# A change to a kernel

A Trainium2 kernel in raw Bass. Each change is traced through the code before it is run; then its result is given, and at the end why.

## The inputs

From the reference program:

~~~python
kernel_name = 'mk_prb_d2_jaxref_r8_5f08c1'
~~~

The reference program's inputs, by name, type and shape:

~~~text
L0_attn_x: float32 [1, 2048, 256]
L0_attn_Wqk: float32 [256, 256]
L0_attn_bqk: float32 [256]
L0_attn_Wv: float32 [256, 256]
L0_attn_bv: float32 [256]
L0_attn_Wu: float32 [256, 256]
L0_attn_bu: float32 [256]
L0_attn_Wo: float32 [256, 256]
L0_attn_bo: float32 [256]
L0_attn_ln_g: float32 [256]
L0_attn_ln_b: float32 [256]
L0_ffn_router_weight: float32 [8, 256]
L0_ffn_sh_gate: float32 [1024, 256]
L0_ffn_sh_up: float32 [1024, 256]
L0_ffn_sh_down: float32 [256, 1024]
L0_ffn_r_gate: float32 [128, 256]
L0_ffn_r_up: float32 [128, 256]
L0_ffn_r_down: float32 [256, 128]
L1_attn_W_q: float32 [256, 256]
L1_attn_W_dkv: float32 [64, 256]
L1_attn_W_uk: float32 [256, 64]
L1_attn_W_uv: float32 [256, 64]
L1_attn_W_o_w: float32 [256, 256]
L1_attn_W_o_b: float32 [256]
L1_ffn_gate_w: float32 [704, 256]
L1_ffn_up_w: float32 [704, 256]
L1_ffn_down_w: float32 [256, 704]
L1_ffn_gate_s: float32 [704]
L1_ffn_up_s: float32 [704]
L1_ffn_down_s: float32 [256]
~~~

## The kernel

This version passes the check below. Parts that the changes do not touch are left out, as marked.

~~~python
from contextlib import ExitStack
import concourse.bass as bass
from concourse import mybir
F32 = mybir.dt.float32
F32R = mybir.dt.float32r
BF16 = mybir.dt.bfloat16
ALU = mybir.AluOpType
ACT = mybir.ActivationFunctionType
AX_X = mybir.AxisListType.X
P = 128
T = 2048
D = 256
HEADS = 16
DH = D // HEADS
BLK = 512
NB = T // BLK
TPB = BLK // P
KD = D // P
INTER = 1024
MS = INTER // P
M0 = MS + 1
NR = 8
LAT = 64
M1 = 6
EPS = 1e-5
PAIRS = HEADS // 2
STACK = 3 * DH
QK_SCALE = 1.0 / DH ** 0.5
HI, LO = 0, 1
PASSES = ((HI, HI), (HI, LO), (LO, HI))
NEG = -1e30
RIGHT = "right"
LEADS, LAG = (8, 10, 12, 16), 3
STAGED = 16 * 6
NSTK = 4
RAW1 = KD * 512 + KD * 264 + KD * D + 2 * KD * M0 * P + M0 * D
RAW2 = KD * D + KD * 2 * LAT + 2 * D + 2 * KD * M1 * P + M1 * D + KD * D
def tally(plan, signals):
    count, table = {}, {}
    for step in plan:
        for name, n in signals[step[0]]:
            count[name] = count.get(name, 0) + n
            table[name, step] = count[name]
    return table
def stage1_plan():
    plan = [("ln", 0), ("w", 0), ("w", 1), ("T", 0, 0), ("T", 0, 1), ("wp", 2), ("proj", 0), ("w", 3), ("proj", 1),
            ("proj", 2), ("w", 4), ("proj", 3), ("w", 5), ("xb", 0)]
    for b in range(NB):
        for i in range(TPB):
            if b and i:
                plan.append(("proj", TPB * b + i))
            plan += [("ffn", b, 2 * i), ("ffn", b, 2 * i + 1)]
            if i == 1 and b + 1 < NB:
                plan += [("ln", b + 1), ("xb", b + 1)]
        if b + 1 < NB:
            plan += [("T", b + 1, 0), ("ffn", b, MS), ("comb", b), ("kv", b), ("T", b + 1, 1)]
            plan += [("proj", TPB * (b + 1))]
            plan += [("down", TPB * b + i) for i in range(TPB)]
    b = NB - 1
    plan.remove(("ffn", b, 2 * TPB - 1))
    plan += [("kv", b), ("qT", 0, 0), ("ffn", b, 2 * TPB - 1), ("kvx",), ("qT", 0, 1), ("ffn", b, MS), ("comb", b)]
    plan += [("out", 0, 0), ("out", 0, 1)] + [("down", TPB * b + i) for i in range(3)]
    plan += [("oT", 0, 0), ("down", T // P - 1), ("oT", 0, 1), ("wo", 0, 0), ("wo", 0, 1), ("ln2", 0), ("into2",)]
    return plan
SIGNALS1 = {
    "into2": [("ones_set", 2), ("vv_set", 2)], "into3": [("slot_zero", 5)], "spare": [("slot_zero", 5)],
    "w": [("w_hi", 1), ("w_lo", 1)],
    "wp": [("w_hi", 1), ("wp_lo", 1)],
    "ln": [("stats", TPB), ("aggr", TPB), ("vareps", 1), ("rstd", 1), ("ln_done", TPB)],
    "xb": [("xb_done", 1)],
    "T": [("T_done", 1), ("T_hi", 1), ("T_lo", 1)],
    "proj": [("proj_done", 1), ("z_done", 2), ("top_done", 1), ("zrelu", 1), ("act_z", 2), ("q_done", 1), ("zt", 1), ("quv", 2)],
    "ffn": [("gu_done", 1), ("tanh_done", 1), ("w_done", 1), ("h_raw", 1), ("h_hi", 1), ("h_lo", 1)],
    "kv": [("kv_done", 1)],
    "comb": [("gap", 1), ("egap", 1), ("comb_step", 3)],
    "down": [("down_done", 1), ("routed", 1), ("res_done", 1)],
}
def stage2_plan():
    def chain(b):
        return {"qT": [("qT", b, 0)], "qT'": [("qT", b, 1)], "out": [("out", b, 0)], "out'": [("out", b, 1)],
                "oT": [("oT", b, 0)], "oT'": [("oT", b, 1)], "wo": [("wo", b, 0)],
                "wo'": [("wo", b, 1), ("ln2", b), ("xb2", b)], "xT": [("xT", b, 0)], "xT'": [("xT", b, 1)]}
    plan = [("xb2", 0), ("xT", 0, 0), ("w2", 0), ("xT", 0, 1), ("w2", 1), ("w2", 2), ("w2", 3), ("w2s",), ("w2p", 5), ("w2", 4)]
    for b in range(NB):
        nxt = chain(b + 1) if b + 1 < NB else dict.fromkeys(chain(0), [])
        plan += [("q", b, 0)] + nxt["qT"]
        if b == 0:
            plan += [("w2d",), ("w2", 6), ("w2p", 7)]
        plan += [("f1", b, 0), ("q", b, 1), ("st", b, 0)] + nxt["qT'"]
        plan += [("f1", b, 1), ("c", b)] + nxt["out"] + nxt["out'"]
        plan += [("f1", b, 2), ("v", b, 0), ("f1", b, 3), ("k", b, 0)] + nxt["oT"] + [("f1", b, 4), ("k", b, 1)]
        plan += [("st", b, 1)] + nxt["oT'"] + [("f1", b, 5)] + nxt["wo"] + nxt["wo'"] + [("v", b, 1)]
        if b == NB - 2:
            plan += [("spare",), ("ld", 0, 0), ("ld", 0, 1)]
        plan += [("d1", b, 0)]
        plan += nxt["xT"] + [("d1", b, 1)] + nxt["xT'"]
    return plan
SIGNALS2 = {
    "w2": [("w2_hi", 1), ("w2_lo", 1)],
    "w2p": [("w2_hi", 1), ("w2p_lo", 1)],
    "w2s": [("scaled", 2)],
    "w2d": [("down_scaled", 1)],
    "kvx": [("kv_raw", 1), ("kv_hi", 1), ("kv_lo", 1), ("ln_halved", 2)],
    "qT": [("T2_done", 1), ("T2_hi", 1), ("T2_lo", 1)],
    "oT": [("T2_done", 1), ("T2_hi", 1), ("T2_lo", 1)],
    "xT": [("T2_done", 1), ("T2_hi", 1), ("T2_lo", 1)],
    "out": [("nat_done", 1), ("o_stats", 2), ("o_aggr", 2), ("o_eps", 1), ("o_rstd", 1), ("o_centred", 1),
            ("o_norm", 2), ("o_gate", 1), ("nat_free", 1)],
    "wo": [("nat_done", 1), ("nat_free", 1)],
    "ln2": [("stats2", TPB), ("aggr2", TPB), ("vareps2", 1), ("rstd2", 1), ("ln2_done", TPB)],
    "xb2": [("xb2_done", 1)],
    "q": [("col_done", 1), ("col_hi", 1), ("col_lo", 1)],
# ... lines 113 to 119 left out
def stage3_plan():
    steps = [(j, p) for j in range(NB) for p in range(PAIRS)]
    maxima, ends, begins, turn = [], [], [], []
    for n, s in enumerate(steps):
        begins.append(len(maxima))
        if n < NSTK:
            maxima.append(("ld", *s))
        for n, unit in enumerate((i, c, e) for i in range(TPB) for c in range(s[0] + 1) for e in range(2)):
            maxima.append(("mx", *s, *unit))
            if n == 3:
                maxima += turn
        turn = [("mt", *s)]
        maxima.append(("mr", *s))
        ends.append(len(maxima) + 6)
    maxima += turn
    plan, done, products, extras = [], 0, [], []
    for n, s in enumerate(steps):
        count = TPB * (s[0] + 1)
        for kt in range(count):
            after = ends[n + 1] - ends[n] if n + 1 < len(steps) else 0
            goal = min(len(maxima), ends[n] + LEADS[s[0]] + kt * after // count)
            if n + NSTK < len(steps):
                goal = min(goal, begins[n + NSTK])
            goal = max(done, goal)
            half = max((done + goal) // 2, min(goal, ends[n]))
            plan += maxima[done:half]
            plan.append(("sxd" if kt >= TPB * s[0] else "sx", *s, kt))
            if kt == count - 1 and n + NSTK < len(steps):
                plan.append(("ld", *steps[n + NSTK]))
            plan += maxima[half:goal]
            done = goal
            products.append(("pv", *s, kt))
            if len(products) > LAG:
                step = products.pop(0)
                plan.append(step)
                if step[3] == TPB * (step[1] + 1) - 1:
                    plan.append(("cx", *step[1:3]))
                    extras.append(("ct", *step[1:3]))
                    if step[2] == PAIRS - 1:
                        extras += [(kind, step[1], i) for i in range(TPB) for kind in ("fa", "fb")]
                elif extras:
                    plan.append(extras.pop(0))
    plan += products + extras
    plan += [("cx", *steps[-1]), ("ct", *steps[-1]), ("fa", NB - 1, 0)]
    for i in range(TPB):
        plan += [("fa", NB - 1, i + 1)] * (i + 1 < TPB) + [("fz", NB - 1, i)]
    return plan
def whole_plan():
    plan2, plan3 = stage2_plan(), stage3_plan()
    loads = [s for s in plan3 if s[0] == "ld" and s[1] == 0 and s[2] < NSTK]
    first = [("sxd", 0, 0, kt) for kt in range(TPB)]
    plan3 = [s for s in plan3 if s not in loads + first]
    cut = plan3.index(("mx", 0, 2, 0, 0, 0))
    head, plan3 = plan3[:cut], plan3[cut:]
    b = NB - 1
    take = lambda n: [head.pop(0) for _ in range(min(n, len(head)))]
    HOOKS = [("q", b, 1), ("f1", b, 0), ("f1", b, 1), ("f1", b, 2), ("c", b), ("v", b, 0), ("f1", b, 3), ("k", b, 0),
             ("f1", b, 4), ("k", b, 1), ("f1", b, 5), ("v", b, 1)]
    plan = []
    for s in plan2:
        if s == ("d1", b, 1):
            plan.append(first[0])
        plan.append(s)
        if s in HOOKS:
            plan += take(2)
        if s == ("v", b, 1):
            plan += take(len(head))
    return stage1_plan() + plan + [("into3",)] + loads[2:] + first[1:] + plan3
SIGNALS3 = {
    "ld": [],
    "mx": [("mx_done", 1), ("mx_red", 1)],
    "mr": [("m_all", 1)],
    "mt": [("m_turned", 1), ("m_neg", 1)],
    "sx": [("s_done", 1), ("p_exp", 1)],
    "sxd": [("s_done", 1), ("p_exp", 1), ("p_masked", 1)],
    "pv": [("pv_done", 1)],
    "cx": [("cx_out", 1)],
    "ct": [("cx_turned", 1), ("cx_rden", 1), ("cx_norm", 2)],
    "fa": [("fin_turned", 1), ("fin_hi", 1), ("fin_lo", 1)],
    "fb": [("fin_done", 1), ("fin_sum", 1)],
    "fz": [("fin_done", 1), ("fin_sum", 1)],
}
def build(nc, A, out):
    plan3 = stage3_plan()
    plan = whole_plan()
    at = tally(plan, {**SIGNALS1, **SIGNALS2, **SIGNALS3})
    def before(step, kinds, n=1):
        where = plan.index(step) if step else len(plan)
        for s in reversed(plan[:where]):
            if s[0] in kinds:
                n -= 1
                if n == 0:
                    return s
        return None
    ctx = ExitStack()
    with ctx:
        def sb(name, shape, dt=F32, scope=ctx, side=None):
            return scope.enter_context(nc.sbuf_tensor(name, shape, dt, side=side))
# ... lines 218 to 243 left out
        bo0 = sb("bo0", [P, D], F32, s1)
        xT1 = sb("xT1", [P, 2, KD, BLK], F32R, s1)
        z = sb("z", [P, 2, 776], F32, s1)
        zr = sb("zr", [P, 2, D], F32, s1)
        ez = sb("ez", [P, 2, D], F32, s1)
        tz = sb("tz", [P, 2, 2 * D], F32, s1)
        vn = sb("vn", [P, 2, TPB, D], F32, s1)
        tg1 = sb("tg1", [P, 2, BLK], F32, s1)
        hr1 = sb("hr1", [P, 2, BLK], F32, s1)
        raw1 = sb("raw1", [P, RAW1], F32, raw_scope)
        raw_scope.close()
        hT1 = sb("hT1", [P, 2, M0, BLK], F32R, s1)
        top = sb("top", [P, T // P, 8], F32, s1)
        gate = sb("gate", [P, 4, T // P], F32, s1)
# ... lines 258 to 274 left out
        bo1 = sb("bo1", [P, D], F32, s2)
        xT2 = sb("xT2", [P, 2, KD, BLK], F32R, s2)
        cT = sb("cT", [P, 2, BLK], F32R, s2)
        tg2 = sb("tg2", [P, 2, BLK], F32, s2)
        hr2 = sb("hr2", [P, 2, BLK], F32, s2)
        raw2 = sb("raw2", [P, RAW2], F32, raw2_scope)
        raw2_scope.close()
        qks = sb("qks", [P, 2, 2, BLK], F32R, s2)
        hT2 = sb("hT2", [P, 2, M1, BLK], F32R, s2)
        s2.close()
        s12.close()
        early = ExitStack()
        ks01 = sb("ks01", [P, 2, T], F32R, early, RIGHT)
        qs02 = sb("qs02", [P, 3, 2, BLK], F32R, early, RIGHT)
        cmask = sb("cmask", [P, BLK], F32, early, RIGHT)
        junk = sb("junk", [P, 2, BLK], BF16, early, RIGHT)
        mT = sb("mT", [2 * TPB, 2, P], F32R, early, RIGHT)
        mxp = sb("mxp", [P, 2, 2 * TPB, NB], F32, early, RIGHT)
        mall = sb("mall", [P, 2, 2 * TPB], F32, early, RIGHT)
        pr = sb("pr", [P, 4, 2, BLK], F32, early, RIGHT)
        ks23 = sb("ks23", [P, 2, T], F32R, s23)
        qs3 = sb("qs3", [P, 2, BLK], F32R, s23)
        ks = [ks01[:, 0, :], ks01[:, 1, :], ks23[:, 0, :], ks23[:, 1, :]]
        qs = [qs02[:, 0], qs02[:, 1], qs02[:, 2], qs3[:]]
        cxT = sb("cxT", [P, 2, 2 * P], F32, s23)
        rden = sb("rden", [P, 2, 2, 4], F32, s23)
        cx = sb("cx", [P, 2, TPB, D], F32, s23)
        fT = sb("fT", [P, 2, 2, KD, P], F32R, s23)
        yo = sb("yo", [P, 2, D], F32, s23)
        s23.close()
        early.close()
        bank = [ctx.enter_context(nc.psum_tensor(f"bank{i}", [P, 512], F32)) for i in range(4)]
        pairA = ctx.enter_context(nc.psum_tensor("pairA", [P, 2, 512], F32))
        pairB = ctx.enter_context(nc.psum_tensor("pairB", [P, 2, 512], F32))
        gu = [pairA, pairB]
        scr_q = nc.dram_tensor("scr_q", [HEADS, STACK + 1, T], F32, kind="Internal").ap()
        scr_k = nc.dram_tensor("scr_k", [HEADS, STACK + 1, T], F32, kind="Internal").ap()
        names = {n for sig in (SIGNALS1, SIGNALS2, SIGNALS3) for v in sig.values() for n, _ in v}
        names |= {"x_first", "x_rest", "z_bias_in", "qv_in", "gate_up_in", "down_in", "const_in", "mhalf_set",
                  "small2_in", "large2_in", "vec2_in", "ones_set", "ones_stored", "vv_set", "cmask_in", "ident_in", "slot_zero"}
        names |= {f"staged{b}{which}" for b in range(NB) for which in range(2)}
        names |= {f"stack_in{i}" for i in range(NSTK)} | {f"{n}{i}" for n in ("m_row", "fin_stored") for i in range(2)}
        S = {n: ctx.enter_context(nc.semaphore(n)) for n in sorted(names)}
        def wait(eng, name, step):
            eng.wait_ge(S[name], at[name, step])
        def wait_stacks(eng, j, p):
            s = j * PAIRS + p
            eng.wait_ge(S[f"stack_in{s % NSTK}"], 64 * (s // NSTK + 1))
        def wait_row(eng, s):
            eng.wait_ge(S[f"m_row{s % 2}"], 32 * (s // 2 + 1))
        def last(kind):
            return before(None, (kind,))
        def stage1_over(eng):
            for name, kinds in (("down_done", "down"), ("kv_done", "kv"), ("res_done", "down"), ("h_hi", "ffn"),
                                ("h_lo", "ffn"), ("act_z", "proj"), ("quv", "proj"), ("q_done", "proj"), ("egap", "comb")):
                wait(eng, name, last(kinds))
        def stage2_over(eng):
            for name, kinds in (("nat_done", "d1"), ("nat_free", "d1"), ("col_lo", "k"), ("T2_hi", "xT"), ("T2_lo", "xT"),
                                ("h2_hi", "f1"), ("h2_lo", "f1"), ("o_gate", "out")):
                wait(eng, name, last(kinds))
            for which in range(2):
                eng.wait_ge(S[f"staged{NB - 1}{which}"], STAGED)
        def product(pe, out, lhsT, rhs, n, start=True, stop=True):
            steps = [(k, a, b) for k in range(n) for a, b in PASSES]
            for i, (k, a, b) in enumerate(steps):
                mm = pe.matmul(out, lhsT(a, k), rhs(b, k), start=start and i == 0, stop=stop and i == len(steps) - 1)
            return mm
        def tiles(i, w=P):
            return slice(i * w, (i + 1) * w)
        def landing(raw, shapes):
            at, views = 0, []
            for k, n in shapes:
                views.append(raw[:, at:at + k * n].rearrange("p (k n) -> p k n", k=k))
                at += k * n
            return views
        split1 = [wqv, wur, wg, wup, wdn, wo0]
        raw1v = landing(raw1, [(t.shape[2], t.shape[3]) for t in split1])
# ... lines 352 to 358 left out
        def halves2(i):
            if i in (2, 3):
                return raw2v[i][0:LAT, 0, :], split2[i][:, HI, :], split2[i][:, LO, :]
            return raw2v[i], split2[i][:, HI], split2[i][:, LO]
        bank_kv, bank_T, bank_n = bank[0], bank[1], bank[2:4]
# ... lines 364 to 367 left out
        turn_of = {"down": "down_done", "mx": "mx_done", "fz": "fin_done"}
        def nat_bank(step):
            return None if step[0] == "proj" else (at[turn_of.get(step[0], "nat_done"), step] - 1) % 2
        nat_users = {}
        holder = [None, None]
        for s in plan:
            if s[0] in nat_free:
                mine = (0, 1) if nat_bank(s) is None else (nat_bank(s),)
                nat_users[s] = [h for i, h in enumerate(holder) if i in mine and h]
                for i in mine:
                    holder[i] = s
        def wait_nat(pe, step):
            for user in nat_users[step]:
                wait(pe, nat_free[user[0]], user)
        def wait_shared(pe, step):
            prev = before(step, tuple(shared_free))
            if prev:
                wait(pe, shared_free[prev[0]], prev)
        block = ctx.enter_context(nc.Block())
        @block.sync
        def _(sp):
# ... lines 389 to 402 left out
            for i in range(8):
                to = raw2v[i][0:LAT, 0, :] if i in (2, 3) else raw2v[i]
                source = A[source2[i]] if i in (2, 3) else A[source2[i]].rearrange("(k p) n -> p k n", p=P)
                sp.dma_start(to, source).then_inc(S[arrived2[i][0]], 16)
            sp.dma_start(gs1[:], A["gate_s1"]).then_inc(S["vec2_in"], 16)
            sp.dma_start(us1[:], A["up_s1"]).then_inc(S["vec2_in"], 16)
            sp.dma_start(ds1[:], A["down_s1"].partition_broadcast(P)).then_inc(S["vec2_in"], 16)
            sp.dma_start(bo1[:], A["b_o1"].partition_broadcast(P)).then_inc(S["vec2_in"], 16)
            sp.wait_ge(S["ones_set"], 2)
            for c in range(T // P):
                sp.dma_start(scr_k[:, STACK, tiles(c)], ones_row[:, 1, :]).then_inc(S["ones_stored"], 16)
                sp.dma_start(scr_q[:, STACK, tiles(c)], ones_row[:, 0, :]).then_inc(S["ones_stored"], 16)
            out_v = out.rearrange("(n p) d -> p n d", p=P)
            for step in plan:
                if step[0] == "st":
                    _, b, which = step
                    wait(sp, "col_lo", (("q", "k")[which], b, 1))
                    scratch, parts = ((scr_q, (HI, HI, LO)), (scr_k, (HI, LO, HI)))[which]
                    for hf in range(2):
                        for r, part in enumerate(parts):
                            sp.dma_start(scratch[hf * 8:(hf + 1) * 8, tiles(r, DH), tiles(b, BLK)],
                                         qks[:, part, hf, :].bitcast(F32)).then_inc(S[f"staged{b}{which}"], 16)
                elif step[0] == "ld":
                    _, j, p = step
                    s = j * PAIRS + p
                    if p == 0:
                        for which in range(2):
                            sp.wait_ge(S[f"staged{j}{which}"], STAGED)
                    if s == 0:
                        sp.wait_ge(S["ones_stored"], 2 * 16 * (T // P))
                        wait(sp, "o_gate", last("out"))
                        sp.dma_start(cmask[:], A["causal"]).then_inc(S["cmask_in"], 16)
                    if s < NSTK:
                        sp.wait_ge(S["slot_zero"], (2, 4, 6, 10)[s])
                    else:
                        jj, pp = divmod(s - NSTK, PAIRS)
                        wait(sp, "s_done", ("sxd", jj, pp, TPB * (jj + 1) - 1))
                    for e in range(2):
                        sp.dma_start(ks[s % NSTK][64 * e:64 * e + STACK + 1, 0:(j + 1) * BLK].bitcast(F32),
                                     scr_k[2 * p + e, :, 0:(j + 1) * BLK]).then_inc(S[f"stack_in{s % NSTK}"], 16)
                        sp.dma_start(qs[s % NSTK][64 * e:64 * e + STACK + 1, e, :].bitcast(F32),
                                     scr_q[2 * p + e, :, tiles(j, BLK)]).then_inc(S[f"stack_in{s % NSTK}"], 16)
                elif step[0] == "mt":
                    _, j, p = step
                    s = j * PAIRS + p
                    wait(sp, "m_neg", step)
                    for e in range(2):
                        sp.dma_start(qs[s % NSTK][64 * e + STACK:64 * e + STACK + 1, e, :].bitcast(F32),
                                     mT[TPB * e:TPB * (e + 1), s % 2, :].bitcast(F32)).then_inc(S[f"m_row{s % 2}"], 16)
                elif step[0] in ("fb", "fz"):
                    _, j, i = step
                    wait(sp, "fin_sum", step)
                    sp.dma_start(out_v[:, TPB * j + i, :], yo[:, i % 2, :]).then_inc(S[f"fin_stored{i % 2}"], 16)
            for parity in range(2):
                sp.wait_ge(S[f"fin_stored{parity}"], 16 * (T // P // 2))
        @block.tensor
        def _(pe):
            def turn(psum, src, i):
                return pe.transpose(psum, src, ident[:])
            pe.wait_ge(S["ident_in"], 16)
            scores = 0
            for step in plan:
                kind = step[0]
                if kind == "into2":
                    stage1_over(pe)
                elif kind == "into3":
                    stage2_over(pe)
                    wait(pe, "w2p_lo", ("w2p", 7))
                elif kind == "T":
# ... lines 472 to 474 left out
                    for i in range(TPB):
                        mm = turn(bank_T[:, tiles(i)], xn1[:, i, tiles(k)], i)
                    mm.then_inc(S["T_done"], 1)
                elif kind == "proj":
                    n = step[1]
# ... lines 480 to 484 left out
                    lhs = lambda a, k: xT1[:, a, k, tiles(i)]
                    product(pe, bank_n[0][:], lhs, lambda a, k: wqv[:, a, k, :], KD)
                    product(pe, bank_n[1][:, 0:264], lhs, lambda a, k: wur[:, a, k, :], KD).then_inc(S["proj_done"], 1)
                elif kind == "ffn":
                    _, b, m = step
# ... lines 490 to 495 left out
                    rhs = lambda a, k: xT1[:, a, k, :]
                    product(pe, gu[f % 2][:, 0, :], lambda a, k: wg[:, a, k, tiles(m)], rhs, KD)
                    product(pe, gu[f % 2][:, 1, :], lambda a, k: wup[:, a, k, tiles(m)], rhs, KD).then_inc(S["gu_done"], 1)
                elif kind == "kv":
                    b = step[1]
                    for i in range(TPB):
# ... lines 502 to 504 left out
                        for hf in range(2):
                            mm = pe.matmul(bank_kv[:, tiles(hf)], qn[:, n, tiles(hf)], vn[:, b % 2, i, tiles(hf)],
                                           start=(n == 0 and hf == 0), stop=(n == T // P - 1), skip_group_check=True)
                    mm.then_inc(S["kv_done"], 1)
                elif kind == "down":
                    n = step[1]
# ... lines 511 to 519 left out
                elif kind in ("qT", "oT", "xT"):
# ... lines 521 to 526 left out
                    for i in range(TPB):
                        src = qn[:, TPB * b + i, tiles(k)] if kind == "qT" else on[:, i, tiles(k)]
                        mm = turn(bank_T[:, tiles(i)], src, i)
                    mm.then_inc(S["T2_done"], 1)
                elif kind in ("out", "wo", "v", "d1"):
                    _, b, pair = step
# ... lines 533 to 546 left out
                    for t in range(2):
                        i = 2 * pair + t
                        lhs = lambda a, k: qT2[:, a, k, tiles(i)]
                        if kind == "out":
                            for hf in range(2):
                                mm = product(pe, o[:, t * D + hf * P:t * D + hf * P + P],
                                             lambda a, k: qT2[:, a, hf, tiles(i)], lambda a, k: kvb[:, a, hf, :], 1)
                        elif kind == "wo":
                            mm = product(pe, o[:, tiles(t, D)], lhs, lambda a, k: wo0[:, a, k, :], KD)
                        elif kind == "v":
                            mm = product(pe, o[:, tiles(t, D)], lambda a, k: cT[0:LAT, a, tiles(i)],
                                         lambda a, k: wv1[:, a, :], 1)
                        else:
                            mm = product(pe, o[:, tiles(t, D)], lambda a, m: hT2[:, a, m, tiles(i)],
                                         lambda a, m: wd1[:, a, m, :], M1)
                    mm.then_inc(S["nat_done"], 1)
                elif kind in ("q", "c", "k"):
                    b = step[1]
                    prev = before(step, ("q", "c", "k"))
                    if prev:
                        wait(pe, "col_lo", prev)
                    else:
                        wait(pe, "kv_raw", ("kvx",))
                    rhs = lambda a, k: xT2[:, a, k, :]
                    if kind == "q":
                        wait(pe, "T2_lo", ("xT", b, 1))
                        wait(pe, "w2_lo", ("w2", 0))
                        mm = product(pe, bank[0][:], lambda a, k: wq1[:, a, k, tiles(step[2])], rhs, KD)
                    elif kind == "c":
                        wait(pe, "w2_lo", ("w2", 1))
                        mm = product(pe, bank[0][:], lambda a, k: wc1[:, a, k, :], rhs, KD)
                    else:
                        wait(pe, "col_lo", ("c", b))
                        wait(pe, "w2_lo", ("w2", 2))
                        mm = product(pe, bank[0][:], lambda a, k: wk1[:, a, tiles(step[2])],
                                     lambda a, k: cT[0:LAT, a, :], 1)
                    mm.then_inc(S["col_done"], 1)
                elif kind == "f1":
                    _, b, m = step
                    f = b * M1 + m
                    if f == 0:
                        wait(pe, "w2_lo", ("w2", 4))
                        wait(pe, "w2p_lo", ("w2p", 5))
                    if f >= 2:
                        wait(pe, "h2_raw", ("f1", *divmod(f - 2, M1)))
                    rhs = lambda a, k: xT2[:, a, k, :]
                    product(pe, gu[f % 2][:, 0, :], lambda a, k: wg1[:, a, k, tiles(m)], rhs, KD)
                    product(pe, gu[f % 2][:, 1, :], lambda a, k: wu1[:, a, k, tiles(m)], rhs, KD)\
                        .then_inc(S["gu2_done"], 1)
                elif kind == "mx":
                    _, j, p, i, c, e = step
                    slot = (j * PAIRS + p) % NSTK
                    wait_stacks(pe, j, p)
                    w = BLK if c < j else (i + 1) * P
                    wait_nat(pe, step)
                    pe.matmul(bank_n[nat_bank(step)][:, 0:w], qs[slot][:, e, tiles(i)], ks[slot][:, c * BLK:c * BLK + w],
                              start=True, stop=True).then_inc(S["mx_done"], 1)
                elif kind == "mt":
                    _, j, p = step
                    wait(pe, "m_all", ("mr", j, p))
                    wait_shared(pe, step)
                    pe.transpose(bank[1][0:2 * TPB, 0:P], mall[:, (j * PAIRS + p) % 2, :], ident[:])\
                        .then_inc(S["m_turned"], 1)
                elif kind in ("sx", "sxd"):
                    _, j, p, kt = step
                    slot = (j * PAIRS + p) % NSTK
                    off = max(0, kt - TPB * j) * P
                    wait_row(pe, j * PAIRS + p)
                    if scores >= 2:
                        pe.wait_ge(S["p_exp"], scores - 1)
                    else:
                        wait(pe, "h2_raw", last("f1"))
                    for e in range(2):
                        mm = pe.matmul(gu[scores % 2][:, e, off:], ks[slot][:, tiles(kt)], qs[slot][:, e, off:],
                                       start=True, stop=True)
                    mm.then_inc(S["s_done"], 1)
                    scores += 1
                elif kind == "pv":
                    _, j, p, kt = step
                    own = ("sxd" if kt >= TPB * j else "sx", j, p, kt)
                    g = at["s_done", own] - 1
                    off = max(0, kt - TPB * j) * P
                    wait(pe, "p_masked" if own[0] == "sxd" else "p_exp", own)
                    if kt == 0 and (j or p):
                        wait(pe, "cx_out", before(step, ("cx",)))
                    elif kt == 0:
                        wait(pe, "col_lo", last("k"))
                        wait(pe, "nat_free", last("v"))
                    todo = [(e, hf) for hf in range(2) for e in range(2) if off < (hf + 1) * 2 * P]
                    for e, hf in todo:
                        lo = max(off, hf * 2 * P)
                        c = 2 * e + hf
                        mm = pe.matmul(bank[0][32 * c:32 * c + 32, lo - hf * 2 * P:2 * P], vv[:, kt, 2 * p + e, :],
                                       pr[:, g % 4, e, lo:(hf + 1) * 2 * P], start=(kt == 0),
                                       stop=(kt == TPB * j + 2 * hf + 1))
                    mm.then_inc(S["pv_done"], 1)
                elif kind == "ct":
                    _, j, p = step
                    wait(pe, "cx_out", ("cx", j, p))
                    wait_shared(pe, step)
                    for t in range(2):
                        mm = pe.transpose(bank[1][:, tiles(t)], cxT[:, p % 2, tiles(t)], ident[:])
                    mm.then_inc(S["cx_turned"], 1)
                elif kind == "fa":
                    _, j, i = step
                    wait(pe, "cx_norm", ("ct", j, PAIRS - 1))
                    wait_shared(pe, step)
                    for k in range(KD):
                        mm = pe.transpose(bank[1][:, tiles(k)], cx[:, j % 2, i, tiles(k)], ident[:])
                    mm.then_inc(S["fin_turned"], 1)
                elif kind in ("fb", "fz"):
                    _, j, i = step
                    wait(pe, "fin_lo", ("fa", j, i))
                    if kind == "fb":
                        wait_shared(pe, step)
                    else:
                        wait_nat(pe, step)
                    o = bank[1] if kind == "fb" else bank_n[nat_bank(step)]
                    product(pe, o[:, 0:D], lambda a, k: fT[:, i % 2, a, k, :], lambda a, k: wo1[:, a, k, :], KD)\
                        .then_inc(S["fin_done"], 1)
        @block.scalar
        def _(act):
            for step in plan:
                kind = step[0]
                if kind == "into2":
                    stage1_over(act)
                elif kind == "into3":
                    stage2_over(act)
                elif kind in ("w", "wp"):
# ... lines 676 to 692 left out
                elif kind == "ffn":
# ... lines 694 to 696 left out
                    if f >= 2:
                        wait(act, "h_raw", ("ffn", *divmod(f - 2, M0)))
                    act.activation(tg1[:, f % 2, :], gu[f % 2][:, 0, :], ACT.Tanh, scale=0.5).then_inc(S["tanh_done"], 1)
                    wait(act, "h_raw", step)
                    if f == 0:
# ... lines 702 to 777 left out
                elif kind == "cx":
# ... lines 779 to 781 left out
                    if s >= 2:
                        wait(act, "cx_turned", ("ct", *divmod(s - 2, PAIRS)))
                    act.activation(cxT[:, p % 2, :], bank[0][:, 0:2 * P], ACT.Copy).then_inc(S["cx_out"], 1)
                elif kind == "fa":
# ... lines 786 to 793 left out
        def _(dve):
# ... lines 795 to 826 left out
            def low(out, raw, hi, sem, scale=1.0):
                if scale == 1.0:
                    dve.tensor_tensor(out, raw, hi, ALU.subtract).then_inc(S[sem], 1)
                else:
                    dve.scalar_tensor_tensor(out, raw, scale, hi, ALU.mult, ALU.subtract).then_inc(S[sem], 1)
            for step in plan:
# ... lines 833 to 856 left out
                elif kind == "proj":
# ... lines 858 to 861 left out
                    if n >= 2:
                        wait(dve, "quv", ("proj", n - 2))
                        wait(dve, "q_done", ("proj", n - 2))
                    dve.tensor_tensor(z[:, n % 2, 0:512], bank_n[0][:], bias_z[:, 0:512], ALU.add).then_inc(S["z_done"], 1)
                    dve.tensor_tensor(z[:, n % 2, 512:776], bank_n[1][:, 0:264], bias_z[:, 512:776], ALU.add)\
                        .then_inc(S["z_done"], 1)
# ... lines 868 to 942 left out
                elif kind == "out":
# ... lines 944 to 947 left out
                    if prev:
                        wait(dve, "nat_free", prev)
                    wait(dve, *(("T2_done", ("xT", b - 1, 1)) if b else ("T_done", last("T"))))
                    wait(dve, "ln_halved", ("kvx",))
                    normalise_gain(lambda t: o[:, tiles(t, D)], lambda t: on[:, 2 * pair + t, :], lng[:], lnb[:], 2,
                                   ("o_stats", "o_aggr", "o_eps", "o_rstd", ["o_centred", "nat_free"], "o_norm"),
                                   {n: at[n, step] for n in ("o_stats", "o_aggr", "o_rstd", "o_centred", "nat_free")})
                elif kind == "wo" or kind == "d1":
# ... lines 956 to 958 left out
                    wait(dve, "nat_done", step)
                    wait(dve, *(("xb2_done", ("xb2", b)) if kind == "d1" else ("res_done", ("down", TPB * b + TPB - 1))))
                    dve.tensor_tensor(x[:, n:n + 2, :], o[:].rearrange("p (t d) -> p t d", t=2), x[:, n:n + 2, :], ALU.add)\
                        .then_inc(S["nat_free"], 1)
# ... lines 963 to 978 left out
                elif kind == "v":
# ... lines 980 to 982 left out
                    wait(dve, "nat_done", step)
                    dve.wait_ge(S["vv_set"], 2)
                    dve.tensor_copy(vv[:, n:n + 2, :, 0:DH], o[:].rearrange("p (t h d) -> p t h d", t=2, h=HEADS))\
                        .then_inc(S["nat_free"], 1)
# ... lines 987 to 997 left out
                elif kind == "mx":
# ... lines 999 to 1006 left out
                    if c < j:
                        dve.tensor_reduce(to, scores[:], AX_X, ALU.max).then_inc(S["mx_red"], 1)
                    else:
                        w = (i + 1) * P
                        if units >= 2:
                            dve.wait_ge(S["mx_red"], units - 1)
                        dve.tensor_tensor_reduce(junk[:, units % 2, 0:w], scores[:, 0:w], cmask[:, BLK - w:], 1.0, 0.0,
                                                 ALU.add, ALU.max, to).then_inc(S["mx_red"], 1)
                elif kind == "mr":
                    _, j, p = step
                    s = j * PAIRS + p
                    wait(dve, "mx_red", ("mx", j, p, TPB - 1, j, 1))
                    if s >= 2:
                        wait(dve, "m_turned", ("mt", *divmod(s - 2, PAIRS)))
                    dve.tensor_reduce(mall[:, s % 2, :], mxp[:, s % 2, :, 0:j + 1], AX_X, ALU.max).then_inc(S["m_all"], 1)
                elif kind == "ct":
# ... lines 1023 to 1042 left out
                elif kind in ("fb", "fz"):
# ... lines 1044 to 1046 left out
                    if n >= 2:
                        dve.wait_ge(S[f"fin_stored{i % 2}"], 16 * (n // 2))
                    o = bank[1] if kind == "fb" else bank_n[nat_bank(step)]
                    dve.tensor_tensor(yo[:, i % 2, :], o[:, 0:D], x[:, n, :], ALU.add).then_inc(S["fin_sum"], 1)
        @block.gpsimd
        def _(pool):
            pool.memset(mhalf[:], -0.5).then_inc(S["mhalf_set"], 1)
            pool.wait_ge(S["mhalf_set"], 1)
            def power(which, count, sem_in, value, sem_out):
                pool.wait_ge(S[sem_in], value)
                pool.tensor_tensor(rstd[:, which, 0:count], veps[:, which, 0:count], mhalf[:, 0:count], ALU.pow)\
                    .then_inc(S[sem_out], 1)
            for step in plan:
                kind = step[0]
                if kind == "into2":
                    stage1_over(pool)
                    pool.memset(ones_row[:, 0], 0.0).then_inc(S["ones_set"], 1)
                    pool.memset(ones_row[:, 1], 1.0).then_inc(S["ones_set"], 1)
                    pool.memset(vv[:, :, :, DH + 1:], 0.0).then_inc(S["vv_set"], 1)
                    pool.memset(vv[:, :, :, DH], 1.0).then_inc(S["vv_set"], 1)
                elif kind == "spare":
                    wait(pool, "T2_done", ("qT", NB - 1, 1))
                    wait(pool, "o_gate", last("out"))
                    for slot in range(2):
                        pool.memset(ks[slot].bitcast(F32), 0.0).then_inc(S["slot_zero"], 1)
                        pool.memset(qs[slot].bitcast(F32), 0.0).then_inc(S["slot_zero"], 1)
                    pool.memset(qs[2].bitcast(F32), 0.0).then_inc(S["slot_zero"], 1)
                elif kind == "into3":
                    stage2_over(pool)
                    for columns in (slice(0, BLK), slice(BLK, T)):
                        for slot in range(2, NSTK):
                            pool.memset(ks[slot][:, columns].bitcast(F32), 0.0).then_inc(S["slot_zero"], 1)
                    pool.memset(qs[3].bitcast(F32), 0.0).then_inc(S["slot_zero"], 1)
                elif kind == "ln":
                    if step[1]:
                        wait(pool, "ln_done", ("ln", step[1] - 1))
                    power(0, TPB, "vareps", at["vareps", step], "rstd")
                elif kind == "xb":
                    b = step[1]
                    wait(pool, "ln_done", ("ln", b))
                    pool.wait_ge(S["x_rest"], 32)
                    sl = tiles(b, TPB)
                    pool.tensor_tensor(x[:, sl, :], x[:, sl, :], bo0[:].unsqueeze(1).broadcast_to([P, TPB, D]), ALU.add)\
                        .then_inc(S["xb_done"], 1)
                elif kind == "wp":
                    i = step[1]
                    wait(pool, "w_hi", step)
                    pool.tensor_tensor(split1[i][:, LO], raw1v[i], split1[i][:, HI], ALU.subtract)\
                        .then_inc(S["wp_lo"], 1)
                elif kind == "proj":
                    n = step[1]
                    b, i = divmod(n, TPB)
# ... lines 1099 to 1118 left out
                elif kind == "out":
# ... lines 1120 to 1126 left out
                    wait(pool, "o_norm", step)
                    sl = slice(2 * pair, 2 * pair + 2)
                    n = TPB * b + 2 * pair
                    pool.tensor_tensor(on[:, sl, :], on[:, sl, :], un[:, n:n + 2, :], ALU.mult).then_inc(S["o_gate"], 1)
# ... lines 1131 to 1156 left out
def kernel(**inputs):
# ... lines 1158 to 1161 left out
    def padded(w, axis):
        pad = [(0, 0)] * w.ndim
        pad[axis] = (0, M1 * P - w.shape[axis])
        return np.pad(w, pad)
# ... lines 1166 to 1198 left out
    for name, value in laid.items():
        value = np.ascontiguousarray(value)
        arrays[f"in_{name}"] = value
        aps[name] = nc.dram_tensor(f"in_{name}", value.shape, mybir.dt.from_np(value.dtype), kind="ExternalInput").ap()
    out = nc.dram_tensor("out_y", (T, D), F32, kind="ExternalOutput").ap()
# ... lines 1204 to 1207 left out
~~~

## The check

Each version is built for the chip and then run in the instruction-level simulator with its race detector on. The run must end, and the outputs must be finite and agree with the reference within bounds. A version can fail by a data race, a semaphore race, a deadlock, NaN or inf, wrong values, a read of memory that it has not written, or a refusal by the build. The simulator fills memory that was never written with NaN and refuses most reads of bytes that still belong to an earlier tile. The race detector takes semaphore waits and drains, with what follows from them, as order. Queue order serves between TensorE's matmuls and transposes, except in the row-tile case below; on another engine it does not order a compute instruction's write after an earlier compute instruction's read, whatever the distance. It also counts as data races, when nothing orders them, two engines on one PSUM bank and 32-partition quadrant, reads included; two matmuls from different row tiles of one tiling mode into one bank and quadrant; and two Pool instructions in which different Q7 cores both read or both write the same 16 partitions, the cores being counted from each operand's start partition. A wait on an engine's compute instruction covers its earlier compute instructions. Most reads of SBUF or PSUM bytes last written under another tensor's name are refused, padding included.

## Change 1, to the kernel above

~~~diff
--- before.py
+++ after.py
@@ -31,6 +31,7 @@
 NEG = -1e30
 RIGHT = "right"
 LEADS, LAG = (8, 10, 12, 16), 3
+EARLY = 3
 STAGED = 16 * 6
 NSTK = 4
 RAW1 = KD * 512 + KD * 264 + KD * D + 2 * KD * M0 * P + M0 * D
@@ -63,7 +64,7 @@
     plan += [("oT", 0, 0), ("down", T // P - 1), ("oT", 0, 1), ("wo", 0, 0), ("wo", 0, 1), ("ln2", 0), ("into2",)]
     return plan
 SIGNALS1 = {
-    "into2": [("ones_set", 2), ("vv_set", 2)], "into3": [("slot_zero", 5)], "spare": [("slot_zero", 5)],
+    "into2": [("ones_set", 2), ("vv_set", 2)], "into3": [("slot_zero", 3)], "spare": [("slot_zero", 5)],
     "w": [("w_hi", 1), ("w_lo", 1)],
     "wp": [("w_hi", 1), ("wp_lo", 1)],
     "ln": [("stats", TPB), ("aggr", TPB), ("vareps", 1), ("rstd", 1), ("ln_done", TPB)],
@@ -91,7 +92,7 @@
         plan += [("f1", b, 2), ("v", b, 0), ("f1", b, 3), ("k", b, 0)] + nxt["oT"] + [("f1", b, 4), ("k", b, 1)]
         plan += [("st", b, 1)] + nxt["oT'"] + [("f1", b, 5)] + nxt["wo"] + nxt["wo'"] + [("v", b, 1)]
         if b == NB - 2:
-            plan += [("spare",), ("ld", 0, 0), ("ld", 0, 1)]
+            plan += [("spare",)] + [("ld", 0, p) for p in range(EARLY)]
         plan += [("d1", b, 0)]
         plan += nxt["xT"] + [("d1", b, 1)] + nxt["xT'"]
     return plan
@@ -169,8 +170,9 @@
     loads = [s for s in plan3 if s[0] == "ld" and s[1] == 0 and s[2] < NSTK]
     first = [("sxd", 0, 0, kt) for kt in range(TPB)]
     plan3 = [s for s in plan3 if s not in loads + first]
-    cut = plan3.index(("mx", 0, 2, 0, 0, 0))
-    head, plan3 = plan3[:cut], plan3[cut:]
+    cut = plan3.index(("mx", 0, EARLY, 0, 0, 0))
+    head = [s for s in plan3[:cut] if s[0] in ("mx", "mr", "mt")]
+    plan3 = [s for s in plan3 if s not in head]
     b = NB - 1
     take = lambda n: [head.pop(0) for _ in range(min(n, len(head)))]
     HOOKS = [("q", b, 1), ("f1", b, 0), ("f1", b, 1), ("f1", b, 2), ("c", b), ("v", b, 0), ("f1", b, 3), ("k", b, 0),
@@ -184,7 +186,7 @@
             plan += take(2)
         if s == ("v", b, 1):
             plan += take(len(head))
-    return stage1_plan() + plan + [("into3",)] + loads[2:] + first[1:] + plan3
+    return stage1_plan() + plan + [("into3",)] + loads[EARLY:] + first[1:] + plan3
 SIGNALS3 = {
     "ld": [],
     "mx": [("mx_done", 1), ("mx_red", 1)],
@@ -294,7 +296,9 @@
         pr = sb("pr", [P, 4, 2, BLK], F32, early, RIGHT)
         ks23 = sb("ks23", [P, 2, T], F32R, s23)
         qs3 = sb("qs3", [P, 2, BLK], F32R, s23)
-        ks = [ks01[:, 0, :], ks01[:, 1, :], ks23[:, 0, :], ks23[:, 1, :]]
+        ks = [ks23[:, 0, :], ks23[:, 1, :], ks01[:, 0, :], ks01[:, 1, :]]
+        def k_stack(j, p):
+            return ks[p % NSTK] if j else ks01[:, p % 2, tiles(p // 2, BLK)]
         qs = [qs02[:, 0], qs02[:, 1], qs02[:, 2], qs3[:]]
         cxT = sb("cxT", [P, 2, 2 * P], F32, s23)
         rden = sb("rden", [P, 2, 2, 4], F32, s23)
@@ -433,12 +437,14 @@
                         wait(sp, "o_gate", last("out"))
                         sp.dma_start(cmask[:], A["causal"]).then_inc(S["cmask_in"], 16)
                     if s < NSTK:
-                        sp.wait_ge(S["slot_zero"], (2, 4, 6, 10)[s])
+                        sp.wait_ge(S["slot_zero"], (2, 4, 5, 6)[s])
                     else:
                         jj, pp = divmod(s - NSTK, PAIRS)
                         wait(sp, "s_done", ("sxd", jj, pp, TPB * (jj + 1) - 1))
+                    if s == PAIRS:
+                        sp.wait_ge(S["slot_zero"], 8)
                     for e in range(2):
-                        sp.dma_start(ks[s % NSTK][64 * e:64 * e + STACK + 1, 0:(j + 1) * BLK].bitcast(F32),
+                        sp.dma_start(k_stack(j, p)[64 * e:64 * e + STACK + 1, 0:(j + 1) * BLK].bitcast(F32),
                                      scr_k[2 * p + e, :, 0:(j + 1) * BLK]).then_inc(S[f"stack_in{s % NSTK}"], 16)
                         sp.dma_start(qs[s % NSTK][64 * e:64 * e + STACK + 1, e, :].bitcast(F32),
                                      scr_q[2 * p + e, :, tiles(j, BLK)]).then_inc(S[f"stack_in{s % NSTK}"], 16)
@@ -599,7 +605,7 @@
                     wait_stacks(pe, j, p)
                     w = BLK if c < j else (i + 1) * P
                     wait_nat(pe, step)
-                    pe.matmul(bank_n[nat_bank(step)][:, 0:w], qs[slot][:, e, tiles(i)], ks[slot][:, c * BLK:c * BLK + w],
+                    pe.matmul(bank_n[nat_bank(step)][:, 0:w], qs[slot][:, e, tiles(i)], k_stack(j, p)[:, c * BLK:c * BLK + w],
                               start=True, stop=True).then_inc(S["mx_done"], 1)
                 elif kind == "mt":
                     _, j, p = step
@@ -617,7 +623,7 @@
                     else:
                         wait(pe, "h2_raw", last("f1"))
                     for e in range(2):
-                        mm = pe.matmul(gu[scores % 2][:, e, off:], ks[slot][:, tiles(kt)], qs[slot][:, e, off:],
+                        mm = pe.matmul(gu[scores % 2][:, e, off:], k_stack(j, p)[:, tiles(kt)], qs[slot][:, e, off:],
                                        start=True, stop=True)
                     mm.then_inc(S["s_done"], 1)
                     scores += 1
@@ -1068,15 +1074,14 @@
                     wait(pool, "T2_done", ("qT", NB - 1, 1))
                     wait(pool, "o_gate", last("out"))
                     for slot in range(2):
-                        pool.memset(ks[slot].bitcast(F32), 0.0).then_inc(S["slot_zero"], 1)
+                        pool.memset(ks01[:, slot].bitcast(F32), 0.0).then_inc(S["slot_zero"], 1)
                         pool.memset(qs[slot].bitcast(F32), 0.0).then_inc(S["slot_zero"], 1)
                     pool.memset(qs[2].bitcast(F32), 0.0).then_inc(S["slot_zero"], 1)
                 elif kind == "into3":
                     stage2_over(pool)
-                    for columns in (slice(0, BLK), slice(BLK, T)):
-                        for slot in range(2, NSTK):
-                            pool.memset(ks[slot][:, columns].bitcast(F32), 0.0).then_inc(S["slot_zero"], 1)
                     pool.memset(qs[3].bitcast(F32), 0.0).then_inc(S["slot_zero"], 1)
+                    for slot in range(2):
+                        pool.memset(ks23[:, slot].bitcast(F32), 0.0).then_inc(S["slot_zero"], 1)
                 elif kind == "ln":
                     if step[1]:
                         wait(pool, "ln_done", ("ln", step[1] - 1))
~~~

### Trace

1. The diff, in order.
 - `EARLY = 3`.
 - `into3` now signals `slot_zero` 3 times instead of 5.
 - `stage2_plan` issues `ld` (0,0), (0,1), (0,2) after `spare`.
 - `whole_plan`: the cut moves to `("mx",0,3,0,0,0)`, `head` keeps only mx/mr/mt, and `plan3` loses exactly those.
 - The return uses `loads[EARLY:]`.
 - `ks` is reordered: slots 0,1 in `ks23`, slots 2,3 in `ks01`. `k_stack` puts the j=0 stacks in 512-column blocks of `ks01`.
 - SP waits `(2, 4, 5, 6)[s]`, and 8 at s==PAIRS.
 - The SP load and the PE `mx` and `sx` steps use `k_stack`.
 - Pool: `spare` zeroes `ks01`; `into3` zeroes `qs[3]`, then both halves of `ks23`.

2. Plan cut. With TPB=4, each j=0 step has 8 mx. `maxima`: step 0 is ld, 8 mx, mr (10). Steps 1 to 3 have ld, 8 mx with an mt after the fourth, mr (11 each). Begins are 0, 10, 21, 32, 43; ends are 16, 27, 38, 49.
 - n=0, kt=0: goal 16+8=24, half 16. kt=1: goal 26, half 25. kt=2: goal 29, half 27. kt=3: goal 32, half 30.
 - After `sxd(0,0,3)` come `ld(0,4)`, `maxima[30:32]`, and `pv(0,0,0)`, since four products exceed LAG 3.
 - n=1, kt=0: goal 35, half 33, so `ld(0,3)`, `sxd(0,1,0)`, then `mx(0,3,0,0,0)`.

3. Does the new cut drag score or product steps into stage 2? Before it stand `ld(0,4)`, `pv(0,0,0)` and `sxd(0,1,0)`. The filter `if s[0] in ("mx", "mr", "mt")` leaves them out of `head`, and `s not in head` keeps them in `plan3`. That comprehension runs before `take` pops anything. The tail becomes `into3`, `ld(0,3)`, `sxd(0,0,1..3)`, `ld(0,4)`, `pv(0,0,0)`, `sxd(0,1,0)`, `mx(0,3,...)`. The fifth score tile reuses `pr[:, 0]` and still follows `pv(0,0,0)`.

4. Head size: 9 + 10 + 10 = 29. Twelve hooks take 24, and `take(len(head))` after `v(b,1)` takes 5. `mt(0,0)` is item 13, at hook 7, after `f1(b,3)`. `mt(0,1)` is item 23, at the last hook. `sxd(0,0,0)` stands before `d1(b,1)` and needs only `m_row0 >= 32`, from `mt(0,0)`. No step is lost.

5. Can early `mx(0,2)` wait for ever? PE waits `stack_in2 >= 64`: two heads, two DMAs of 16 each. `ld(0,2)` waits `slot_zero` 5, all from `spare`, which precedes it and waits on `qT` and the last `out`, both earlier in the plan. `staged0*` and `ones_stored` were awaited at p=0. `mr(0,2)` waits `m_turned` of `(0,0)`, issued earlier on PE. SP reaches `mt(0,0)` before `st(b,1)`; `m_neg` needs maxima and a transpose whose plan places are earlier. No cycle appears.

6. `slot_zero` values. Pool order in `spare`: `ks01[:,0]` 1, `qs[0]` 2, `ks01[:,1]` 3, `qs[1]` 4, `qs[2]` 5. In `into3`: `qs[3]` 6, `ks23[:,0]` 7, `ks23[:,1]` 8. s=0 needs 2; s=1 needs 4; s=2 needs `ks01[:,0]` and `qs[2]`, so 5; s=3 needs `ks01[:,1]` and `qs[3]`, so 6. The tally 5+3 agrees with 8. All increments come from Pool.

7. Padding rows 49..63 and 113..127 are read by matmuls over 128 partitions. For j=0 every block lies in a `ks01` half zeroed over all 2048 columns. For j>=1, slots 0,1 are `ks23`; the first such load is s=8, held by `sp.wait_ge(S["slot_zero"], 8)`. Load s=9 follows on SP's queue behind that wait. Neither reads unwritten bytes, and the names match: `memset` writes under `ks23` and `ks01`.

8. Block geometry: p=0..7 gives half p%2, block p//2 = 0,0,1,1,2,2,3,3. p=7 takes columns 1536..2047, in bounds. In `mx`, c=0 and w<=512; in `sxd`, `tiles(kt)` with kt<=3 ends at 512. `tiles` is defined later in the same scope but before any call. All operands still start at partition 0 (or 64e for DMA), with unchanged dtypes, so legality is not altered.

9. Is a j=0 block overwritten while still read? `ld(0,4)` writes `ks01[:,0,1024:1536]`, untouched since the memset; its `qs[0]` is released by `s_done` of `(0,0,3)`. `ld(1,0)` and `ld(1,1)` go into `ks23`. `ld(1,2)` writes `ks01[:,0,0:1024]`, blocks of p=0 and 2, after `s_done` of `(0,6,3)`. `ld(1,3)` writes half 1 after `(0,7,3)`. The Trainium skill's TensorE page says matmuls start and complete in program order, so earlier mx and score matmuls are covered. `ld(2,2)` covers 0:1536 after `(1,6)`, again past every j=0 reader. Later trips reuse each slot four steps apart, as `s_done` requires.

10. Is physical space free earlier than before? `ks01` and `qs02`, including `qs[2]`, were already zeroed whole in `spare`; the new early writes lie inside them. `mxp`, `mall` and `junk` are `early` buffers that pairs 0 and 1 already use in that window, and `mT` is one that pair 0 already uses there. `ks23` and `qs3` are still first written after `stage2_over(pool)`. No allocation changed.

11. PSUM. `mx(0,2)` in stage 2 uses `bank_n`. `holder` and `nat_users` are rebuilt from the new plan, so `wait_nat` names the real last holder, for `v` and `d1` as well. `mt(0,1)` uses `bank[1]` behind `wait_shared`, which also follows the plan. The 24 early mx keep their alternating parity.

12. Buffers shared between pairs: pair 2 reuses `mxp[:, 0]` after `mr(0,0)`, and the `mt` read-out reuses `mT`. Those DVE and ACT lines (999 to 1006, 702 to 777) are left out. The relative order of mx, mr and mt is unchanged, but the waits themselves cannot be confirmed. The printed `mall` guard, `m_turned` of s-2, holds in the new order.

13. Other completion waits: the `qs[1]` row DMA for `mt(0,1)` follows `m_neg`, hence `m_all` and all mx of that pair; `sxd(0,1,0)` waits `m_row1 >= 32`. The `qs[2]` row is written only by `mt(0,2)`, still in stage 3.

14. Weighing: no printed line yields a fault. The riskiest new access is `ld(1,2)` over the j=0 blocks of `ks01`, closed by `wait(sp, "s_done", ("sxd", jj, pp, ...))`; next is the late zeroing of `ks23`, closed by the wait for 8. The forecast is a pass, with the remaining doubt in the unseen DVE waits.

Verdict before the run: it passes the check (chance of passing: 87 in 100).

### Result

The version passed the check.

## Why change 1 passed

A near version deadlocked:

~~~text
DeadlockException: Deadlock detected!
simulate(): machine quiescent with 7 timeline(s) still parked — deadlock:
  Core 0: PE waits for PL, PL waits for ACT, ACT waits for PE.
  Core 0: PE is stuck at I-2999 (EventSemaphore, just before kernel.py:644): p_masked (Sem169) is 0 and must be >= 2. PL I-13298 (TensorScalarAffineSelect, kernel.py:1159) would add 1, but PL is stuck at it; 127 more instructions would add to it.
  Core 0: PL is stuck at I-13298 (TensorScalarAffineSelect, kernel.py:1159): p_exp (Sem168) is 0 and must be >= 1. ACT I-8736 (Activation, kernel.py:781) would add 1, but comes 1 instruction after I-8735, where ACT is stuck; 319 more instructions would add to it.
[cut]
~~~

From that version to this one:

~~~diff
--- before.py
+++ after.py
@@ -172,5 +172,6 @@
     plan3 = [s for s in plan3 if s not in loads + first]
     cut = plan3.index(("mx", 0, EARLY, 0, 0, 0))
-    head, plan3 = plan3[:cut], plan3[cut:]
+    head = [s for s in plan3[:cut] if s[0] in ("mx", "mr", "mt")]
+    plan3 = [s for s in plan3 if s not in head]
     b = NB - 1
     take = lambda n: [head.pop(0) for _ in range(min(n, len(head)))]
~~~

The dangerous place is the cut in `whole_plan`. The old bound, `("mx", 0, 2, 0, 0, 0)`, is item 22 of `maxima`, counted from 0. It is emitted between `sxd(0,0,0)` and `sxd(0,0,1)`, before any product or second-pair score, so a plain slice was safe. With `EARLY = 3` the bound is item 33. By then the plan also holds `ld(0,4)`, `pv(0,0,0)` and `sxd(0,1,0)`.

`head = [s for s in plan3[:cut] if s[0] in ("mx", "mr", "mt")]` leaves those three in `plan3`, after `first[1:]`.

The near version kept `plan3[:cut]` whole, a head of 32. Twelve hooks take 24, and `take(len(head))` issues the last 8 after `v(b,1)`, ahead of `first[0]`. PE therefore meets `pv(0,0,0)` before `sxd(0,0,0)`, the score it consumes. `tally` numbers `sxd(0,1,0)` 1 and `sxd(0,0,0)` 2. That matches `p_masked` "is 0 and must be >= 2": PE waits for Pool, Pool for ACT's `p_exp`, ACT for PE, which never reaches either score. The rule, from code and message: an engine cannot wait on a result whose producer stands later in its own stream.

The storage move holds too: j=0 stacks occupy separate blocks of `ks01`, zeroed in `spare`, and `ks23` is first loaded after `sp.wait_ge(S["slot_zero"], 8)`.

On a chip. No chip run of this version is shown, and a pass in the simulator leaves that open.

The trace in hindsight. The forecast was right. Steps 2 and 3 decided it: they found the three foreign steps before the cut and the filter that keeps them out of `head`.
Step 4's items 13 and 23 are right when counted from 0. Its "needs only `m_row0 >= 32`" is false: `sxd(0,0,0)` also waits `h2_raw` of the last `f1`.
Step 13, "The `qs[2]` row is written only by `mt(0,2)`": each `ld` into that slot and later `mt` steps such as `mt(0,6)` write it too.
Step 12 rested on left-out DVE and ACT lines; the pass settles that doubt for the simulator.

To carry over. When a cut in a merged plan moves later, list every kind of step now before it, and check that none waits on a step that the merge issues afterwards on the same engine.
